# A change to a kernel

A Trainium2 kernel in raw Bass. Each change is traced through the code before it is run; then its result is given, and at the end why.

## The inputs

The reference program's inputs, by name, type and shape:

~~~text
L0_attn_inputs: float32 [32, 256, 128]
L0_attn_Wq: float32 [128, 64]
L0_attn_Wk: float32 [128, 64]
L0_attn_Wg1: float32 [128, 16]
L0_attn_Wg2: float32 [16, 64]
L0_attn_Wv: float32 [128, 128]
L0_attn_Wg: float32 [128, 128]
L0_attn_bg: float32 [128]
L0_attn_Wo: float32 [128, 128]
L0_ffn_gate_w: float32 [8, 128]
L0_ffn_w1: float32 [8, 128, 512]
L0_ffn_w2: float32 [8, 512, 128]
~~~

## The kernel

This version passes the check below. Parts that the changes do not touch are left out, as marked.

~~~python
from contextlib import ExitStack
import concourse.bass as bass
import numpy as np
from concourse import mybir
F32 = mybir.dt.float32
F32R = mybir.dt.float32r
BF16 = mybir.dt.bfloat16
I32 = mybir.dt.int32
U32 = mybir.dt.uint32
ALU = mybir.AluOpType
ACT = mybir.ActivationFunctionType
AX = mybir.AxisListType
P = 128
D = 128
H, DK, DV = 16, 4, 8
HK = H * DK
NB, L = 32, 256
TOKENS = NB * L
E, F = 8, 512
# ... lines 20 to 22 left out
UNIT = 512
TL = UNIT // P
UNITS = TOKENS // UNIT
XB = 4
G = 4
TS = 256
ST = TS // P
TILES = (2 * TOKENS - E) // TS + E
REGION = TOKENS + TS
RB = 4
DUMP = E * REGION
ROW = D + 3
F_DEST, F_EXPERT, F_DIFF = D, D + 1, D + 2
NOWHERE = 1.0e6
CG = 4
TT = TOKENS // P
GROUPS = TT // CG
RC = 8
class Step:
    def __init__(self, i, c, m=2):
        self.i, self.c, self.m = i, c, m
    def __add__(self, k):
        return Step(self.i, self.c + k, self.m)
    def __sub__(self, k):
        return Step(self.i, self.c - k, self.m)
    @property
    def n(self):
        return self.i * self.m + self.c
    def of(self, k):
        return self.c % k
    def turns(self, k):
        return self.i * (self.m // k) + self.c // k
    @property
    def par(self):
        return self.of(2)
    @property
    def half(self):
        return self.turns(2)
def wait(eng, sem, value):
    if isinstance(value, int) and value <= 0:
        return
    eng.wait_ge(sem, value)
def steps(eng, first, loop_from, loop_to, last, m, body):
    loop_to -= (loop_to - loop_from) % m
    for s in range(first, loop_from):
        body(Step(s // m, s % m, m), s)
    with eng.Fori(loop_from // m, loop_to // m) as i:
        for c in range(m):
            body(Step(i, c, m), None)
    for s in range(loop_to, last + 1):
# ... lines 73 to 80 stand in the diff
            return ctx.enter_context(nc.sbuf_tensor(name, shape, dt))
        def sb_twice(name, rounded, shape):
            with nc.sbuf_tensor(name, shape, F32) as first:
                pass
            return first, sb(rounded, shape, F32R)
        def sem(name):
            return ctx.enter_context(nc.semaphore(name))
        rows = nc.dram_tensor("expert_rows", (DUMP + TS, ROW), F32).ap()
        ybuf = nc.dram_tensor("expert_out", (2 * TOKENS, D), F32).ap()
# ... lines 90 to 106 stand in the diff
        tri_b = sb("tri_b", [P, 2, P], BF16)
        WK, WQ, WG, WD, WV = range(5)
        wx = sb("wx", [P, WV + G, P])
        wxp = sb("wxp", [P, 2, WV + G, P], F32R)
        wg1t = sb("wg1t", [16, P])
        wg2 = sb("wg2", [16, HK])
        eps = sb("eps", [P, 2])
# ... lines 114 to 120 stand in the diff
        soft = sb("soft", [P, UNIT])
        dec = sb("dec", [P, 2, UNIT])
        kv = sb("kv", [P, G, UNIT])
        state, state_r = sb_twice("state", "state_r", [P, 2, G, UNIT])
        gate = sb("gate", [P, 2, UNIT])
        osq = sb("osq", [P, UNIT])
# ... lines 127 to 129 left out
        on = sb("on", [P, 2, UNIT])
        go = sb("go", [P, UNIT])
        st6 = sb("st6", [P, TL, 6])
        mv = sb("mv", [P, TL, 2])
# ... lines 134 to 142 stand in the diff
        mask = sb("mask", [P, 2, TL + 1, E], BF16)
        sbase = sb("sbase", [P, TL, E])
# ... lines 145 to 151 stand in the diff
        padi = sb("padi", [P, E], I32)
        cnti = sb("cnti", [P, E], I32)
        cnts = sb("cnts", [P, E], I32)
# ... lines 155 to 173 left out
        y0 = state[:].rearrange("p u g (t d) -> p (u g) t d", d=D)
        y1 = w1s[:].rearrange("p r (t d) -> p r t d", d=D)
        cs6 = sb("cs6", [P, CG, 6])
# ... lines 177 to 180 left out
        const_in = sem("const_in")
        expert_in = sem("expert_in")
        dump_in = sem("dump_in")
        x_in = [sem(f"x_in{k}") for k in range(XB)]
        setup_pool = sem("setup_pool")
        setup_dve, late_dve = sem("setup_dve"), sem("late_dve")
# ... lines 187 to 193 stand in the diff
            sem(s) for s in ("abs_sb", "sexp_sb", "sln_sb", "lsd_sb", "dec_sb", "gate_sb"))
        kv_sb, scan_sb, qst_sb = sem("kv_sb"), sem("scan_sb"), sem("qst_sb")
        o_ps, osq_sb, hss_sb, hln_sb, hrs_sb, on_sb = (
            sem(s) for s in ("o_ps", "osq_sb", "hss_sb", "hln_sb", "hrs_sb", "on_sb"))
        on_t, go_sb, wo_ps = sem("on_t"), sem("go_sb"), sem("wo_ps")
# ... lines 199 to 205 stand in the diff
        scattered = [sem("scattered0"), sem("scattered1")]
        cnt_ps, tchain, pad_sb, table_sb, padded = (
            sem(s) for s in ("cnt_ps", "tchain", "pad_sb", "table_sb", "padded"))
        rows_in = [sem(f"rows_in{k}") for k in range(RB)]
        bx_ps, bx_sb, bw_sb = sem("bx_ps"), sem("bx_sb"), sem("bw_sb")
        h_ps, h_sb, yo_ps, yo_sb = (sem(s) for s in ("h_ps", "h_sb", "yo_ps", "yo_sb"))
        fth_sb, fchain, field_read = sem("fth_sb"), sem("fchain"), sem("field_read")
        returned = [sem(f"returned{k}") for k in range(RB)]
        y_in = [sem(f"y_in{k}") for k in range(RC)]
        ya_ps, yr_sb, cchain, cln_sb, crs_sb, csh_sb, co_sb, cl_sb = (
            sem(s) for s in ("ya_ps", "yr_sb", "cchain", "cln_sb", "crs_sb", "csh_sb", "co_sb", "cl_sb"))
# ... lines 217 to 223 stand in the diff
            eng.sem_inc(pool_passed if eng is nc.gpsimd else dve_passed, 1)
        @block.sync
        def _(sp):
            def load_x(s, k):
# ... lines 228 to 235 stand in the diff
            for k in range(1, XB):
                load_x(Step(0, k, XB), k)
            sp.dma_start(w1s[:], w1.rearrange("e d f -> d e f")).then_inc(expert_in, 16)
            for e in range(E):
                sp.dma_start(w2s[:, e], w2[e].rearrange("(t p) d -> p t d", p=P)).then_inc(expert_in, 16)
            sp.wait_ge(setup_pool, 4)
            sp.dma_start(rows[DUMP:DUMP + TS, :].rearrange("(p t) d -> p t d", p=P), padrow[:]).then_inc(dump_in, 16)
            steps(sp, XB, XB, UNITS, UNITS - 1, XB, load_x)
            sp.wait_ge(pad_sb, 1)
# ... lines 245 to 262 left out
            for r, q in enumerate(returned):
                sp.wait_ge(q, len(range(r, TILES, RB)) * ST * 16)
            yv = ybuf.rearrange("(c p t) d -> c p (t d)", c=2, p=P)
            def load_y(s):
                if s < GROUPS:
                    wait(sp, ya_ps if s > RC else yr_sb, max(s - RC, 1) if s >= RC else 0)
                    for c, buf in enumerate((y0, y1)):
                        sp.dma_start(buf[:, s % RC].rearrange("p t d -> p (t d)"),
                                     yv[c, :, s * CG * D:(s + 1) * CG * D]).then_inc(y_in[s % RC], 16)
# ... lines 272 to 278 stand in the diff
                load_y(s + RC)
                store(s)
            sp.wait_ge(stored, GROUPS * 16)
        @block.gpsimd
        def _(pool):
            nc.gpsimd.memset(padrow[:, :, 0:D], 0.0).then_inc(setup_pool, 1)
            nc.gpsimd.memset(padrow[:, :, F_DIFF:ROW], 0.0).then_inc(setup_pool, 1)
            nc.gpsimd.memset(padrow[:, :, F_DEST:F_DEST + 1], NOWHERE).then_inc(setup_pool, 1)
# ... lines 287 to 310 stand in the diff
                s = s - 2
                pool.wait_ge(yo_sb, (s.n + 1) * ST)
                settle(pool)
                for t in range(ST):
                    pool.indirect_dma_start(
                        out=ybuf, out_offset=bass.IndirectOffsetOnAxis(ap=fdst[:, s.of(RB), t:t + 1], axis=0),
                        in_=yo[:, s.of(RB), t, :], in_offset=None, bounds_check=2 * TOKENS - 1,
# ... lines 318 to 324 stand in the diff
        @block.scalar
        def _(act):
            nc.scalar.preload_act_table_set("natural_log_exp_and_others")
# ... lines 328 to 336 stand in the diff
                act.wait_ge(d_ps, s.n + 1)
                wait(act, dec_sb, s.n)
                nc.scalar.activation(soft[:], dbank, ACT.Abs).then_inc(abs_sb, 1)
            def softplus(s, k):
# ... lines 341 to 343 left out
                nc.scalar.activation(soft[:], soft[:], ACT.Exp, scale=-1.0).then_inc(sexp_sb, 1)
                act.wait_ge(sexp_sb, s.n + 1)
                nc.scalar.activation(soft[:], soft[:], ACT.Ln, bias=1.0).then_inc(sln_sb, 1)
# ... lines 347 to 380 left out
            def head_root(s, k):
                if has(k, 0, UNITS):
                    act.wait_ge(hss_sb, s.n + 1)
                    wait(act, on_sb, s.n)
                    root(hss[:], hln[:], hrs[:], eps[:, 1:2], hln_sb, hrs_sb, s.n)
            def layer_root(s, k):
                if has(k, 0, UNITS):
                    act.wait_ge(lchain, (s.n + 1) * 8)
                    wait(act, y_sb, s.n * TL)
                    root(mv[:, :, 1], lln[:], lrs[:], eps[:, 0:1], lln_sb, lrs_sb, s.n)
            def layer_apply(s, k):
# ... lines 392 to 442 stand in the diff
                if k == UNITS:
                    split_lead()
                softplus(s + 1, kn)
                layer_root(s - 1, k1)
            steps(act, *SA, body)
# ... lines 448 to 457 left out
            def weigh(s, k):
# ... lines 459 to 464 left out
                for t in range(ST):
                    nc.scalar.activation(yo[:, s.of(RB), t, :], ps[:, 5 + s.par, t * D:(t + 1) * D], ACT.Copy,
                                         scale=fw[:, s.of(RB), t:t + 1]).then_inc(yo_sb, 1)
# ... lines 468 to 479 left out
            def final_root(s):
                if s < GROUPS:
                    act.wait_ge(cchain, (s + 1) * (2 * CG))
                    wait(act, cl_sb, s - 1)
                    root(cmv[:, s % 2, :, 1], cln[:], crs[:, s % 2], eps[:, 0:1], cln_sb, crs_sb, s)
            def final_apply(s):
                if not 0 <= s < GROUPS:
# ... lines 487 to 493 stand in the diff
                final_root(s)
                final_apply(s - 1)
        @block.tensor
        def _(pe):
            pe.wait_ge(const_in, 16 * len(CONSTS))
            def turn(bank, src, tiles, done):
# ... lines 500 to 510 stand in the diff
                    if done is k_ps and m == 2:
                        pe.wait_ge(xrest_sb, s.n + 1)
                    mm = nc.tensor.matmul(bank, wxp[:, a, w, :], xt[:, s.par, b], start=(m == 0), stop=(m == 2))
                mm.then_inc(done, 1)
            def keys(s, k):
                if has(k, 0, UNITS):
                    pe.wait_ge(xt_sb, s.n + 1)
                    wait(pe, kv_sb, s.n * G)
# ... lines 519 to 531 left out
            def values(s, k, g):
                if has(k, 0, UNITS):
                    free = (k_sb, lsd_sb, q_sb, kv_sb)[g]
                    pe.wait_ge(free, s.n * G + 1 if g == 3 else s.n + 1)
                    project(s, vbank[g], WV + g, v_ps)
            def heads(s, k):
                if not has(k, 0, UNITS):
# ... lines 539 to 544 stand in the diff
                                              cen[:, g, :], start=(g == 0), stop=(g == G - 1))
                mm.then_inc(o_ps, 1)
# ... lines 547 to 587 stand in the diff
                    nc.tensor.matmul(pbank[:, t * E:], tri_b[:, 1, :], m[:, 0:(TL - t) * E],
                                     start=False, stop=False)
                for t in range(TL):
                    mm = nc.tensor.matmul(pbank[:, t * E:(t + 1) * E], tri_b[:, 1, :], m[:, TL * E:],
                                          start=False, stop=(t == TL - 1))
                mm.then_inc(pos_ps, 1)
# ... lines 594 to 626 stand in the diff
                    pe.wait_ge(rows_in[s.of(RB)], (s.turns(RB) + 1) * 16)
                    wait(pe, bx_sb, (s.n - 1) * 2)
                    turn(ps[:, 4 + 3 * s.par, :], lambda t: xl[:, s.of(RB), t, 0:D], ST, bx_ps)
            def hidden(s, k):
# ... lines 631 to 635 left out
                for f in range(FT):
                    for m, (a, b) in enumerate(PARTS):
                        mm = nc.tensor.matmul(ps[:, 2 * s.par + f // 2, (f % 2) * TS:(f % 2 + 1) * TS],
# ... lines 639 to 642 left out
            def outputs(s, k):
# ... lines 644 to 648 left out
                for t in range(ST):
                    for f in range(FT):
                        mm = nc.tensor.matmul(
# ... lines 652 to 657 left out
            def bodyb(s, k):
                k1, k2, kn = (None,) * 3 if k is None else (k - 1, k - 2, k + 1)
# ... lines 660 to 673 left out
        def _(dve):
# ... lines 675 to 690 left out
            dve.wait_ge(setup_dve, 7 + G)
            v.tensor_tensor(wxp[:, 1, 0:WV], wx[:, 0:WV], wxp[:, 0, 0:WV].bitcast(F32), ALU.subtract
                            ).then_inc(setup_dve, 1)
            def log_sigmoid_d(s, k):
                if has(k, 0, UNITS):
                    dve.wait_ge(sln_sb, s.n + 1)
                    v.scalar_tensor_tensor(out=soft[:], in0=dbank, scalar=0.0, in1=soft[:], op0=ALU.min,
                                           op1=ALU.subtract).then_inc(lsd_sb, 1)
# ... lines 699 to 705 stand in the diff
                    dve.wait_ge(w1hi_sb, n + 1)
                    v.tensor_tensor(w1lo[:, e:e + 2, :], w1s[:, e:e + 2, :], w1hi[:, e:e + 2, :].bitcast(F32),
                                    ALU.subtract).then_inc(w1lo_sb, 1)
            def keys_values(s, k, g):
                if has(k, 0, UNITS):
                    if g == 0:
                        dve.wait_ge(k_sb, s.n + 1)
                    dve.wait_ge(v_ps, s.n * G + g + 1)
                    wait(dve, scan_sb, (s.n - 1) * G + g + 1)
                    v.tensor_tensor(kv[:, g], vbank[g], ks[:, s.par], ALU.mult).then_inc(kv_sb, 1)
# ... lines 716 to 735 left out
            def head_apply(s, k):
                if has(k, 0, UNITS):
                    dve.wait_ge(hrs_sb, s.n + 1)
                    wait(dve, on_t, s.n - 1)
                    v.scalar_tensor_tensor(out=on[:, s.par].rearrange("p (h e) -> p h e", e=DV),
                                           in0=obank.rearrange("p (h e) -> p h e", e=DV), scalar=DV ** 0.5,
                                           in1=hrs[:].unsqueeze(2).to_broadcast([P, TL * H, DV]),
                                           op0=ALU.mult, op1=ALU.mult).then_inc(on_sb, 1)
            def apply_gate(s, k):
                if has(k, 0, UNITS):
                    dve.wait_ge(on_t, s.n + 1)
                    dve.wait_ge(gate_sb, s.n + 1)
                    wait(dve, wo_ps, s.n)
                    v.tensor_tensor(go[:], tbank, gate[:, s.par], ALU.mult).then_inc(go_sb, 1)
            def layer_stats(s, k):
                if not has(k, 0, UNITS):
# ... lines 752 to 758 stand in the diff
                    v.bn_aggr(mv[:, t, :], st6[:, t, :]).then_inc(lchain, 1)
            def layer_shift(s, k):
                if has(k, 0, UNITS):
                    dve.wait_ge(lrs_sb, s.n + 1)
                    wait(dve, y_sb, s.n * TL)
                    v.scalar_tensor_tensor(out=lsh[:], in0=mv[:, :, 0], scalar=-1.0, in1=lrs[:],
                                           op0=ALU.mult, op1=ALU.mult).then_inc(lsh_sb, 1)
# ... lines 766 to 775 stand in the diff
                dve.wait_ge(rchain, s.n * 9 + TL)
# ... lines 777 to 786 stand in the diff
                dve.wait_ge(rchain, s.n * 9 + 8)
# ... lines 788 to 793 stand in the diff
                dve.wait_ge(rchain, (s.n + 1) * 9)
                v.tensor_tensor(mask[:, s.par, 0:TL], oneh[:, :, 0, :], oneh[:, :, 1, :], ALU.add).then_inc(mask_sb, 1)
            def mask_sums(s, k):
                if not has(k, 0, UNITS):
                    return
                dve.wait_ge(mask_sb, s.n + 1)
                dve.wait_ge(carry_sb, s.n + 1)
                wait(dve, pos_ps, s.n)
                with nc.allow_low_precision(reason="counts up to TT are exact"):
                    v.tensor_reduce(mask[:, 1 - s.par, TL, :], mask[:, s.par].rearrange("p t e -> p e t"), AX.X,
                                    ALU.add).then_inc(carry_sb, 1)
            def slots(s, k):
                if not has(k, 0, UNITS):
                    return
                dve.wait_ge(pos_ps, s.n + 1)
                v.tensor_tensor(sbase[:], pbank.rearrange("p (t e) -> p t e", e=E),
                                iota_e[:, 1:2, :].to_broadcast([P, TL, E]), ALU.add).then_inc(schain, 1)
                dve.wait_ge(schain, s.n * 2 + 1)
                v.tensor_tensor(sprod[:], oneh[:], sbase[:].unsqueeze(2).to_broadcast([P, TL, 2, E]), ALU.mult
                                ).then_inc(schain, 1)
                dve.wait_ge(schain, s.n * 2 + 2)
                if k is None or k >= 2:
                    dve.wait_ge(scattered[s.par], s.half * (TL * 2 * 16))
# ... lines 817 to 859 stand in the diff
                n[0] += 1
                ins.then_inc(tchain, 1)
                dve.wait_ge(tchain, n[0])
            def over_t(a):
                return a.unsqueeze(1).to_broadcast([P, TILES, E])
# ... lines 865 to 872 stand in the diff
            link(v.scalar_tensor_tensor(out=tstep[:], in0=ntf[:], scalar=-float(TS), in1=iota_e[:, 3, :],
                                        op0=ALU.mult, op1=ALU.add))
            link(v.tensor_tensor(tge[:], over_e(iot[:]), over_t(tend[:]), ALU.is_ge))
            link(v.tensor_tensor(tgs[:], tge[:], over_t(tstep[:]), ALU.mult))
            v.tensor_reduce(texp[:], tge[:], AX.X, ALU.add).then_inc(tchain, 1)
# ... lines 878 to 881 left out
            v.tensor_scalar(row_i[:], trow[:], float(DUMP), None, ALU.min).then_inc(table_sb, 1)
# ... lines 883 to 922 left out
            def bodyb(s, k):
                kn = None if k is None else k + 1
                split_rows(s + 1, kn)
                copy_weights(s + 1, kn)
                fields(s, k)
            steps(dve, *SB, bodyb)
# ... lines 929 to 943 stand in the diff
                dve.wait_ge(yr_sb, s + 1)
# ... lines 945 to 951 stand in the diff
                dve.wait_ge(cchain, s * (2 * CG) + CG)
                wait(dve, csh_sb, s - 1)
                settle(dve)
                for t in range(CG):
                    v.bn_aggr(cmv[:, s % 2, t, :], cs6[:, t, :]).then_inc(cchain, 1)
            def final_shift(s):
# ... lines 958 to 960 left out
                wait(dve, co_sb, (s - 1) * (CG - 1))
                wait(dve, cl_sb, s - 1)
                v.scalar_tensor_tensor(out=csh[:, s % 2], in0=cmv[:, s % 2, :, 0], scalar=-1.0, in1=crs[:, s % 2],
                                       op0=ALU.mult, op1=ALU.mult).then_inc(csh_sb, 1)
# ... lines 965 to 969 left out
_OUT = (P, TT, D)
def kernel(L0_attn_inputs, L0_attn_Wq, L0_attn_Wk, L0_attn_Wg1, L0_attn_Wg2, L0_attn_Wv, L0_attn_Wg, L0_attn_bg,
           L0_attn_Wo, L0_ffn_gate_w, L0_ffn_w1, L0_ffn_w2):
    import concourse.bacc as _bacc
# ... lines 974 to 980 stand in the diff
    }
    head_of_row = np.tile(np.repeat(np.arange(H), DK), 2)
    j_of_row = np.repeat(np.arange(2), HK)
    head_of_col, dv_of_col = np.repeat(np.arange(H), DV), np.tile(np.arange(DV), H)
    same_head = head_of_row[:, None, None] == head_of_col[None, None, :]
    same_dv = (2 * np.arange(G)[None, :, None] + j_of_row[:, None, None]) == dv_of_col[None, None, :]
    center = (same_head * (same_dv - 1.0 / DV)).astype(f32)
    triangle = np.stack([np.triu(np.ones((P, P), f32), 1), np.ones((P, P), f32)], 1)
    steps_ = np.where(np.arange(E) < E - 1, REGION, 2 * DUMP)
    numbers = np.broadcast_to(np.stack([np.arange(E), np.arange(E) * REGION, np.ones(E), steps_]).astype(f32),
                              (P, 4, E))
    def beside(widths, *parts):
        parts = [np.asarray(a).reshape(P, n) for a, n in zip(parts, widths.values(), strict=True)]
        return np.ascontiguousarray(np.concatenate(parts, 1))
# ... lines 995 to 1003 stand in the diff
    out = nc.dram_tensor("out", _OUT, F32, kind="ExternalOutput").ap()
    build(nc, out=out, **aps)
    r = _run(nc, [arrays], core_ids=[0])
    return r.results[0]["out"].transpose(1, 0, 2).reshape(np.asarray(L0_attn_inputs).shape)
~~~

## The check

Each version is built for the chip and then run in the instruction-level simulator with its race detector on. The run must end, and the outputs must be finite and agree with the reference within bounds. A version can fail by a data race, a semaphore race, a deadlock, NaN or inf, wrong values, a read of memory that it has not written, or a refusal by the build. The simulator fills memory that was never written with NaN and refuses most reads of bytes that still belong to an earlier tile. The race detector takes semaphore waits and drains, with what follows from them, as order. Queue order serves between TensorE's matmuls and transposes, except in the row-tile case below; on another engine it does not order a compute instruction's write after an earlier compute instruction's read, whatever the distance. It also counts as data races, when nothing orders them, two engines on one PSUM bank and 32-partition quadrant, reads included; two matmuls from different row tiles of one tiling mode into one bank and quadrant; and two Pool instructions in which different Q7 cores both read or both write the same 16 partitions, the cores being counted from each operand's start partition. A wait on an engine's compute instruction covers its earlier compute instructions. Most reads of SBUF or PSUM bytes last written under another tensor's name are refused, padding included.

## Change 1, to the kernel above

~~~diff
--- before.py
+++ after.py
@@ -73,8 +73,9 @@
         body(Step(s // m, s % m, m), s)
 def has(s, k, count):
     return s is None or 0 <= s - k < count
-SETUP = {"ident": P, "Wg1": 16, "Wv": D, "bg": 1}
-OTHERS = {"center": G * P, "tri": 2 * P, "numbers": 4 * E, "Wo": D, "gate_w": E}
+DE = D + E
+SETUP = {"ident": P, "gate_w": E, "Wg1": 16, "Wv": D, "bg": 1}
+OTHERS = {"center": G * P, "tri": 2 * P, "numbers": 4 * E, "WoT": D, "Wo": D, "Wo_gate": E}
 def build(nc, x, projections, setup, others, Wg2, w1, w2, out):
     with ExitStack() as ctx:
         def sb(name, shape, dt=F32):
@@ -90,17 +91,20 @@
         ps = ctx.enter_context(nc.psum_tensor("ps", [P, 8, 512], F32))
         kbank, dbank, zbank, qbank = (ps[:, b, :] for b in range(4))
         vbank = (kbank, dbank, qbank, kbank)
-        tbank, obank, wbank = ps[:, 4, :], ps[:, 5, :], ps[:, 6, :]
-        lbank = ps[:, 7, 0:TL * E]
-        pbank = ps[:, 7, 64:64 + TL * E]
+        tbank, obank = ps[:, 4, :], ps[:, 5, :]
+        wrows = [ps[:, 6 + t // 2, t % 2 * DE:(t % 2 + 1) * DE] for t in range(TL)]
+        wbank, lbank = [w[:, 0:D] for w in wrows], [w[:, D:DE] for w in wrows]
+        pbank = obank[:, 0:TL * E]
         def columns(name, widths):
             whole, parts, at = sb(name, [P, sum(widths.values())]), [], 0
             for width in widths.values():
                 parts.append(whole[:, at:at + width])
                 at += width
             return whole, parts
-        setup_c, (idn, wg1, wv_c, bgc) = columns("setup_c", SETUP)
-        others_c, (cen, tri_f, iota_e, wo, gw) = columns("others_c", OTHERS)
+        setup_c, (idn, gw, wg1, wv_c, bgc) = columns("setup_c", SETUP)
+        others_c, (cen, tri_f, iota_e, wot, wo, wogw) = columns("others_c", OTHERS)
+        idn_gw = setup_c[:, 0:DE]
+        wo_wogw = others_c[:, sum(OTHERS.values()) - DE:]
         wv = wv_c.rearrange("p (g j h) -> p g j h", g=G, j=2)
         cen = cen.rearrange("p (g d) -> p g d", g=G)
         iota_e = iota_e.rearrange("p (n e) -> p n e", e=E)
@@ -114,7 +118,7 @@
         w1s, w1lo = sb_twice("w1s", "w1lo", [P, E, F])
         w1hi = sb("w1hi", [P, E, F], F32R)
         w2s = sb("w2s", [P, E, FT, D])
-        xs = sb("xs", [P, XB, TL, D])
+        xs = sb("xs", [P, XB, UNIT])
         xt = sb("xt", [P, 2, 2, UNIT], F32R)
         ks = sb("ks", [P, 2, UNIT])
         qs = sb("qs", [P, 2, UNIT])
@@ -134,9 +138,8 @@
         lln = sb("lln", [P, TL])
         lrs = sb("lrs", [P, TL])
         lsh = sb("lsh", [P, TL])
-        ys = sb("ys", [P, 2, TL, ROW])
-        yres = sb("yres", [P, TT, D])
-        yt = sb("yt", [P, UNIT])
+        yres = sb("yres", [P, TT, ROW])
+        diff = sb("diff", [P, TL])
         m8 = sb("m8", [P, TL, 8])
         i8 = sb("i8", [P, TL, 8], U32)
         oneh = sb("oneh", [P, TL, 2, E])
@@ -145,7 +148,6 @@
         sprod = sb("sprod", [P, TL, 2, E])
         slot = sb("slot", [P, 2, TL * 2], I32)
         dest_i = sb("dest_i", [P, TT], I32)
-        dest = sb("dest", [P, TT])
         padrow = sb("padrow", [P, ST, ROW])
         iot_i = sb("iot_i", [P, TILES], I32)
         iot = sb("iot", [P, TILES])
@@ -187,7 +189,7 @@
         pool_passed, dve_passed = sem("pool_passed"), sem("dve_passed")
         wg1t_ps = sem("wg1t_ps")
         wdec_ps = sem("wdec_ps")
-        xt_ps, xt_sb, xrest_sb = sem("xt_ps"), sem("xt_sb"), sem("xrest_sb")
+        xt_sb, xrest_sb = sem("xt_sb"), sem("xrest_sb")
         k_ps, d_ps, q_ps, z_ps, v_ps = (sem(s) for s in ("k_ps", "d_ps", "q_ps", "z_ps", "v_ps"))
         k_sb, q_sb = sem("k_sb"), sem("q_sb")
         abs_sb, sexp_sb, sln_sb, lsd_sb, dec_sb, gate_sb = (
@@ -199,7 +201,8 @@
         lchain, lln_sb, lrs_sb, lsh_sb, y_sb = (
             sem(s) for s in ("lchain", "lln_sb", "lrs_sb", "lsh_sb", "y_sb"))
         w1hi_sb, w1lo_sb = sem("w1hi_sb"), sem("w1lo_sb")
-        y_t, yt_sb, lg_ps, yres_sb = sem("y_t"), sem("yt_sb"), sem("lg_ps"), sem("yres_sb")
+        gw_ps, gw_sb, wogw_ps, diff_sb = (
+            sem(s) for s in ("gw_ps", "gw_sb", "wogw_ps", "diff_sb"))
         rchain, mask_sb = sem("rchain"), sem("mask_sb")
         carry_sb, pos_ps, schain, slot_sb, field_sb, ef_sb, dest_sb = (
             sem(s) for s in ("carry_sb", "pos_ps", "schain", "slot_sb", "field_sb", "ef_sb", "dest_sb"))
@@ -217,7 +220,7 @@
         ysum_sb, stored = sem("ysum_sb"), sem("stored")
         CONSTS = [(setup_c[:], setup), (wg2[:], Wg2), (wx[:, WK:WG + 1, :], projections), (others_c[:], others)]
         SET_UP = 8 + G
-        SA = (0, 4, UNITS - 2, UNITS + 1, 2)
+        SA = (0, XB, UNITS - 2, UNITS + 1, XB)
         SB = (0, 4, TILES - 1, TILES + 1, RB)
         block = ctx.enter_context(nc.Block())
         def settle(eng):
@@ -228,8 +231,7 @@
                 if not has(k, 0, UNITS):
                     return
                 wait(sp, wo_ps, s.n - XB + 1)
-                sp.dma_start(xs[:, s.of(XB)], x[bass.ds(s.n, 1)].rearrange("u p t d -> (u p) t d")
-                             ).then_inc(x_in[s.of(XB)], 16)
+                sp.dma_start(xs[:, s.of(XB)], x[bass.ds(s.n, 1)].rearrange("u p n -> (u p) n")).then_inc(x_in[s.of(XB)], 16)
             load_x(Step(0, 0, XB), 0)
             for dst, src in CONSTS:
                 sp.dma_start(dst, src).then_inc(const_in, 16)
@@ -272,7 +274,7 @@
             def store(s):
                 sp.wait_ge(co_sb, (s + 1) * (CG - 1))
                 sp.wait_ge(cl_sb, s + 1)
-                sp.dma_start(out[:, s * CG:(s + 1) * CG, :], yres[:, s * CG:(s + 1) * CG, :]).then_inc(stored, 16)
+                sp.dma_start(out[:, s * CG:(s + 1) * CG, :], yres[:, s * CG:(s + 1) * CG, 0:D]).then_inc(stored, 16)
             for s in range(RC):
                 load_y(s)
             for s in range(GROUPS):
@@ -287,24 +289,21 @@
             nc.gpsimd.memset(padrow[:, :, F_EXPERT:F_EXPERT + 1], -1.0).then_inc(setup_pool, 1)
             nc.gpsimd.iota(iot_i[:], [[1, TILES]], base=0, channel_multiplier=0).then_inc(setup_pool, 1)
             nc.gpsimd.iota(dest_i[:], [[1, TT]], base=TOKENS // 2, channel_multiplier=TT).then_inc(setup_pool, 1)
-            def scatter(s, k):
-                if not has(k, 0, UNITS):
-                    return
-                pool.wait_ge(y_sb, (s.n + 1) * TL)
-                pool.wait_ge(field_sb, s.n + 1)
-                pool.wait_ge(ef_sb, s.n + 1)
-                pool.wait_ge(dest_sb, s.n + 1)
-                pool.wait_ge(slot_sb, s.n + 1)
+            def scatter(s):
+                pool.wait_ge(y_sb, (s + 1) * TL)
+                pool.wait_ge(field_sb, s + 1)
+                pool.wait_ge(ef_sb, s + 1)
+                pool.wait_ge(dest_sb, 1)
+                pool.wait_ge(slot_sb, s + 1)
                 settle(pool)
                 for t in range(TL):
                     for c in range(2):
                         m = 2 * t + c
                         pool.indirect_dma_start(
-                            out=rows, out_offset=bass.IndirectOffsetOnAxis(ap=slot[:, s.par, m:m + 1], axis=0),
-                            in_=ys[:, s.par, t, :], in_offset=None).then_inc(scattered[s.par], 16)
-            def body(s, k):
-                scatter(s - 2, None if k is None else k - 2)
-            steps(pool, *SA, body)
+                            out=rows, out_offset=bass.IndirectOffsetOnAxis(ap=slot[:, s % 2, m:m + 1], axis=0),
+                            in_=yres[:, s * TL + t, :], in_offset=None).then_inc(scattered[s % 2], 16)
+            for s in range(UNITS):
+                scatter(s)
             def give_back(s, k):
                 if not has(k, 2, TILES):
                     return
@@ -318,7 +317,7 @@
                         oob_is_err=False).then_inc(returned[s.of(RB)], 16)
             steps(pool, *SB, give_back)
             for s in range(GROUPS):
-                last = yres[:, s * CG + CG - 1, :]
+                last = yres[:, s * CG + CG - 1, 0:D]
                 pool.wait_ge(csh_sb, s + 1)
                 nc.gpsimd.tensor_scalar(last, last, crs[:, s % 2, CG - 1:CG], csh[:, s % 2, CG - 1:CG],
                                         ALU.mult, ALU.add).then_inc(cl_sb, 1)
@@ -328,9 +327,9 @@
             act.wait_ge(const_in, 16 * len(CONSTS))
             def copy_xt(s, k):
                 if has(k, 0, UNITS):
-                    act.wait_ge(xt_ps, s.n + 1)
+                    act.wait_ge(x_in[s.of(XB)], (s.turns(XB) + 1) * 16)
                     wait(act, v_ps, (s.n - 1) * G)
-                    nc.scalar.activation(xt[:, s.par, 0], tbank, ACT.Copy).then_inc(xt_sb, 1)
+                    nc.scalar.activation(xt[:, s.par, 0], xs[:, s.of(XB)], ACT.Copy).then_inc(xt_sb, 1)
             def softplus_in(s, k):
                 if not has(k, 0, UNITS):
                     return
@@ -392,51 +391,33 @@
                 if not has(k, 0, UNITS):
                     return
                 act.wait_ge(lsh_sb, s.n + 1)
-                if k is None or k >= 2:
-                    act.wait_ge(scattered[s.par], s.half * (TL * 2 * 16))
-                    act.wait_ge(yres_sb, s.n - 1)
-                    act.wait_ge(y_t, s.n - 1)
                 for t in range(TL):
-                    nc.scalar.activation(ys[:, s.par, t, 0:D], wbank[:, t * D:(t + 1) * D], ACT.Identity,
-                                         bias=lsh[:, t:t + 1], scale=lrs[:, t:t + 1]).then_inc(y_sb, 1)
+                    nc.scalar.activation(yres[:, bass.ds(s.n * TL + t, 1), 0:D].rearrange("p a d -> p (a d)"),
+                                         wbank[t], ACT.Identity, bias=lsh[:, t:t + 1], scale=lrs[:, t:t + 1]
+                                         ).then_inc(y_sb, 1)
             def split_lead():
                 act.wait_ge(expert_in, 16 * (1 + E))
                 for e in range(0, E, 2):
                     nc.scalar.activation(w1hi[:, e:e + 2, :], w1s[:, e:e + 2, :], ACT.Copy).then_inc(w1hi_sb, 1)
-            def copy_yt(s, k):
-                if has(k, 0, UNITS):
-                    act.wait_ge(y_t, s.n + 1)
-                    wait(act, lg_ps, s.n)
-                    nc.scalar.activation(yt[:], tbank, ACT.Copy).then_inc(yt_sb, 1)
-            def keep_y(s, k):
-                if has(k, 0, UNITS):
-                    act.wait_ge(y_sb, (s.n + 1) * TL)
-                    nc.scalar.activation(yres[:, bass.ds(s.n * TL, TL), :], ys[:, s.par, :, 0:D],
-                                         ACT.Copy).then_inc(yres_sb, 1)
             def row_fields(s, k):
                 if not has(k, 0, UNITS):
                     return
                 act.wait_ge(rchain, s.n * 9 + 8)
-                if k is None or k >= 2:
-                    act.wait_ge(scattered[s.par], s.half * (TL * 2 * 16))
-                nc.scalar.activation(ys[:, s.par, :, F_DEST], dest[:, bass.ds(s.n * TL, TL)], ACT.Copy
-                                     ).then_inc(dest_sb, 1)
-                nc.scalar.activation(ys[:, s.par, :, F_EXPERT], i8[:, :, 0], ACT.Copy).then_inc(ef_sb, 1)
-            copy_xt(Step(0, 0), 0)
+                nc.scalar.activation(yres[:, bass.ds(s.n * TL, TL), F_EXPERT], i8[:, :, 0], ACT.Copy
+                                     ).then_inc(ef_sb, 1)
+            copy_xt(Step(0, 0, XB), 0)
             act.wait_ge(setup_dve, SET_UP)
             for stage in (copy_k, softplus_in, copy_q, softplus):
-                stage(Step(0, 0), 0)
+                stage(Step(0, 0, XB), 0)
             def body(s, k):
                 k1, k2, kn = (None,) * 3 if k is None else (k - 1, k - 2, k + 1)
                 decay_exp(s, k)
                 layer_apply(s - 2, k2)
                 square(s - 1, k1)
-                copy_yt(s - 2, k2)
                 head_root(s - 1, k1)
                 copy_xt(s + 1, kn)
                 gates(s, k)
                 copy_k(s + 1, kn)
-                keep_y(s - 2, k2)
                 softplus_in(s + 1, kn)
                 copy_q(s + 1, kn)
                 row_fields(s - 2, k2)
@@ -487,7 +468,7 @@
                     return
                 act.wait_ge(csh_sb, s + 1)
                 for t in range(CG - 1):
-                    row = yres[:, s * CG + t, :]
+                    row = yres[:, s * CG + t, 0:D]
                     nc.scalar.activation(row, row, ACT.Identity, bias=csh[:, s % 2, t:t + 1],
                                          scale=crs[:, s % 2, t:t + 1]).then_inc(co_sb, 1)
             for s in range(GROUPS + 1):
@@ -500,11 +481,6 @@
                 for t in range(tiles):
                     mm = nc.tensor.transpose(bank[:, t * P:(t + 1) * P], src(t), idn)
                 mm.then_inc(done, 1)
-            def turn_x(s, k):
-                if has(k, 0, UNITS):
-                    pe.wait_ge(x_in[s.of(XB)], (s.turns(XB) + 1) * 16)
-                    wait(pe, yt_sb, s.n - 2)
-                    turn(tbank, lambda t: xs[:, s.of(XB), t, :], TL, xt_ps)
             PARTS = ((0, 0), (1, 0), (0, 1))
             def project(s, bank, w, done):
                 for m, (a, b) in enumerate(PARTS):
@@ -539,6 +515,8 @@
                     return
                 pe.wait_ge(qst_sb, (s.n + 1) * G)
                 wait(pe, on_sb, s.n)
+                if k is None or k >= 2:
+                    pe.wait_ge(schain, (s.n - 2) * 2 + 1)
                 for t in range(TL):
                     for g in range(G):
                         mm = nc.tensor.matmul(obank[:, t * P:(t + 1) * P], state[:, s.par, g, t * P:(t + 1) * P],
@@ -547,41 +525,29 @@
             def turn_o(s, k):
                 if has(k, 0, UNITS):
                     pe.wait_ge(on_sb, s.n + 1)
-                    wait(pe, yt_sb, s.n)
-                    wait(pe, xrest_sb, s.n + 3 if k is None else min(s.n + 3, UNITS))
+                    wait(pe, go_sb, s.n)
                     turn(tbank, lambda t: on[:, s.par, t * P:(t + 1) * P], TL, on_t)
             def residual(s, k):
                 if has(k, 0, UNITS):
                     wait(pe, y_sb, s.n * TL)
-                    nc.tensor.matmul(wbank, idn, xs[:, s.of(XB)].rearrange("p t d -> p (t d)"),
-                                     start=True, stop=False)
+                    wait(pe, rchain, s.n * 9)
+                    for t in range(TL):
+                        nc.tensor.matmul(wrows[t], xs[:, s.of(XB), t * P:(t + 1) * P], idn_gw,
+                                         start=(t % 2 == 0), stop=False, skip_group_check=True)
             def project_o(s, k):
                 if not has(k, 0, UNITS):
                     return
                 pe.wait_ge(go_sb, s.n + 1)
                 for t in range(TL):
-                    mm = nc.tensor.matmul(wbank[:, t * P:(t + 1) * P], go[:, t * P:(t + 1) * P], wo,
-                                          start=False, stop=(t == TL - 1))
+                    mm = nc.tensor.matmul(wrows[t], go[:, t * P:(t + 1) * P], wo_wogw,
+                                          start=False, stop=(t % 2 == 1), skip_group_check=True)
                 mm.then_inc(wo_ps, 1)
-            def turn_y(s, k):
-                if has(k, 0, UNITS):
-                    pe.wait_ge(y_sb, (s.n + 1) * TL)
-                    pe.wait_ge(go_sb, s.n + 1)
-                    turn(tbank, lambda t: ys[:, s.par, t, 0:D], TL, y_t)
-            def logits(s, k):
-                if not has(k, 0, UNITS):
-                    return
-                pe.wait_ge(yt_sb, s.n + 1)
-                wait(pe, schain, s.n * 2)
-                for t in range(TL):
-                    mm = nc.tensor.matmul(lbank[:, t * E:(t + 1) * E], yt[:, t * P:(t + 1) * P], gw,
-                                          start=True, stop=True)
-                mm.then_inc(lg_ps, 1)
             def positions(s, k):
                 if not has(k, 0, UNITS):
                     return
                 pe.wait_ge(mask_sb, s.n + 1)
                 wait(pe, carry_sb, s.n + 1)
+                pe.wait_ge(on_sb, s.n + 2 if k is None else min(s.n + 2, UNITS))
                 m = mask[:, s.par].rearrange("p t e -> p (t e)")
                 nc.tensor.matmul(pbank, tri_b[:, 0, :], m[:, 0:TL * E], start=True, stop=False)
                 for t in range(1, TL):
@@ -594,33 +560,33 @@
             nc.tensor.transpose(tbank[0:16, 0:P], wg1, idn).then_inc(wg1t_ps, 1)
             pe.wait_ge(setup_dve, 1)
             nc.tensor.matmul(obank[:, 0:HK], wg1t[:], wg2[:], start=True, stop=True).then_inc(wdec_ps, 1)
-            turn_x(Step(0, 0, XB), 0)
+            nc.tensor.matmul(ps[:, 6, 0:E], tri_f[:, P:2 * P], gw, start=True, stop=True).then_inc(gw_ps, 1)
             pe.wait_ge(setup_dve, SET_UP)
             for stage in (keys, decays, gate_inputs, queries):
                 stage(Step(0, 0, XB), 0)
             pe.wait_ge(setup_dve, SET_UP + 1)
             values(Step(0, 0, XB), 0, 0)
+            pe.wait_ge(gw_sb, 1)
+            nc.tensor.matmul(ps[:, 7, 0:E], wot, gw, start=True, stop=True).then_inc(wogw_ps, 1)
+            pe.wait_ge(gw_sb, 2)
             def body(s, k):
                 k1, k2, kn = (None,) * 3 if k is None else (k - 1, k - 2, k + 1)
                 values(s, k, 1)
-                turn_y(s - 2, k2)
                 values(s, k, 2)
                 values(s, k, 3)
-                turn_x(s + 1, kn)
-                logits(s - 2, k2)
-                residual(s - 1, k1)
                 keys(s + 1, kn)
                 turn_o(s - 1, k1)
+                positions(s - 2, k2)
                 decays(s + 1, kn)
                 gate_inputs(s + 1, kn)
                 queries(s + 1, kn)
-                positions(s - 2, k2)
+                residual(s - 1, k1)
                 project_o(s - 1, k1)
                 values(s + 1, kn, 0)
                 heads(s, k)
             steps(pe, 0, XB, UNITS - 2, UNITS + 1, XB, body)
             pe.wait_ge(carry_sb, UNITS + 1)
-            nc.tensor.matmul(obank[:, 0:E], tri_b[:, 1, :], mask[:, UNITS % 2, TL, :], start=True, stop=True
+            nc.tensor.matmul(kbank[:, 0:E], tri_b[:, 1, :], mask[:, UNITS % 2, TL, :], start=True, stop=True
                              ).then_inc(cnt_ps, 1)
             def turn_rows(s, k):
                 if has(k, 0, TILES):
@@ -699,7 +665,7 @@
             def split_x(s, k):
                 if has(k, 0, UNITS):
                     dve.wait_ge(xt_sb, s.n + 1)
-                    v.tensor_tensor(xt[:, s.par, 1], tbank, xt[:, s.par, 0].bitcast(F32), ALU.subtract
+                    v.tensor_tensor(xt[:, s.par, 1], xs[:, s.of(XB)], xt[:, s.par, 0].bitcast(F32), ALU.subtract
                                     ).then_inc(xrest_sb, 1)
             def split_rest():
                 for n, e in enumerate(range(0, E, 2)):
@@ -752,7 +718,7 @@
                     return
                 dve.wait_ge(wo_ps, s.n + 1)
                 for t in range(TL):
-                    v.bn_stats(st6[:, t, :], wbank[:, t * D:(t + 1) * D]).then_inc(lchain, 1)
+                    v.bn_stats(st6[:, t, :], wbank[t]).then_inc(lchain, 1)
                 dve.wait_ge(lchain, s.n * 8 + TL)
                 settle(dve)
                 for t in range(TL):
@@ -766,10 +732,11 @@
             def top_logits(s, k):
                 if not has(k, 0, UNITS):
                     return
-                dve.wait_ge(lg_ps, s.n + 1)
+                dve.wait_ge(wo_ps, s.n + 1)
+                wait(dve, diff_sb, s.n)
                 settle(dve)
                 for t in range(TL):
-                    v.max(m8[:, t, :], lbank[:, t * E:(t + 1) * E]).then_inc(rchain, 1)
+                    v.max(m8[:, t, :], lbank[t]).then_inc(rchain, 1)
             def top_experts(s, k):
                 if not has(k, 0, UNITS):
                     return
@@ -777,10 +744,8 @@
                 wait(dve, ef_sb, s.n)
                 settle(dve)
                 for t in range(TL):
-                    v.max_index(i8[:, t, :], m8[:, t, :], lbank[:, t * E:(t + 1) * E]).then_inc(rchain, 1)
-                if k is None or k >= 2:
-                    dve.wait_ge(scattered[s.par], s.half * (TL * 2 * 16))
-                v.tensor_tensor(ys[:, s.par, :, F_DIFF], m8[:, :, 1], m8[:, :, 0], ALU.subtract).then_inc(field_sb, 1)
+                    v.max_index(i8[:, t, :], m8[:, t, :], lbank[t]).then_inc(rchain, 1)
+                v.tensor_tensor(diff[:], m8[:, :, 1], m8[:, :, 0], ALU.subtract).then_inc(diff_sb, 1)
             def one_hots(s, k):
                 if not has(k, 0, UNITS):
                     return
@@ -788,6 +753,12 @@
                 v.tensor_tensor(oneh[:], iota_e[:, 0:1, :].unsqueeze(1).to_broadcast([P, TL, 2, E]),
                                 i8[:, :, 0:2].unsqueeze(3).to_broadcast([P, TL, 2, E]),
                                 ALU.is_equal).then_inc(rchain, 1)
+            def row_diff(s, k):
+                if has(k, 0, UNITS):
+                    dve.wait_ge(diff_sb, s.n + 1)
+                    dve.wait_ge(lrs_sb, s.n + 1)
+                    v.tensor_tensor(yres[:, bass.ds(s.n * TL, TL), F_DIFF], diff[:], lrs[:], ALU.mult
+                                    ).then_inc(field_sb, 1)
             def masks(s, k):
                 if not has(k, 0, UNITS):
                     return
@@ -817,43 +788,49 @@
                 with nc.allow_low_precision(reason="whole numbers"):
                     v.tensor_reduce(slot[:, s.par], sprod[:].rearrange("p t c e -> p (t c) e"), AX.X, ALU.add
                                     ).then_inc(slot_sb, 1)
-            split_x(Step(0, 0), 0)
+            split_x(Step(0, 0, XB), 0)
+            dve.wait_ge(gw_ps, 1)
+            v.scalar_tensor_tensor(out=gw, in0=ps[:, 6, 0:E], scalar=-1.0 / D, in1=gw, op0=ALU.mult, op1=ALU.add
+                                   ).then_inc(gw_sb, 1)
             v.tensor_tensor(wxp[:, 1, WV:], wx[:, WV:], wxp[:, 0, WV:].bitcast(F32), ALU.subtract
                             ).then_inc(setup_dve, 1)
             v.memset(mask[:, 0, TL, :], 0.0).then_inc(carry_sb, 1)
             v.tensor_copy(tri_b[:].rearrange("p a q -> p (a q)"), tri_f).then_inc(late_dve, 1)
             dve.wait_ge(setup_pool, 6)
             v.tensor_copy(iot[:], iot_i[:]).then_inc(late_dve, 1)
-            v.tensor_copy(dest[:], dest_i[:]).then_inc(late_dve, 1)
+            v.tensor_copy(yres[:, :, F_DEST], dest_i[:]).then_inc(dest_sb, 1)
+            dve.wait_ge(wogw_ps, 1)
+            v.tensor_copy(wogw, ps[:, 7, 0:E]).then_inc(gw_sb, 1)
             def body(s, k):
                 k1, k2, kn = (None,) * 3 if k is None else (k - 1, k - 2, k + 1)
                 log_sigmoid_d(s, k)
                 layer_shift(s - 2, k2)
                 keys_values(s, k, 0)
                 scan(s, k, 0)
+                one_hots(s - 2, k2)
                 keys_values(s, k, 1)
                 product(s, k, 0)
                 head_sum(s - 1, k1)
                 keys_values(s, k, 2)
                 scan(s, k, 1)
                 keys_values(s, k, 3)
+                row_diff(s - 2, k2)
                 product(s, k, 1)
                 split_x(s + 1, kn)
                 if k == UNITS + 1:
                     split_rest()
-                top_logits(s - 2, k2)
+                masks(s - 2, k2)
                 head_apply(s - 1, k1)
-                top_experts(s - 2, k2)
                 scan(s, k, 2)
-                one_hots(s - 2, k2)
+                mask_sums(s - 2, k2)
                 product(s, k, 2)
                 scan(s, k, 3)
-                masks(s - 2, k2)
                 apply_gate(s - 1, k1)
+                slots(s - 2, k2)
                 product(s, k, 3)
-                mask_sums(s - 2, k2)
-                slots(s - 2, k2)
                 layer_stats(s - 1, k1)
+                top_logits(s - 1, k1)
+                top_experts(s - 1, k1)
             steps(dve, *SA, body)
             n = [0]
             def link(ins):
@@ -865,8 +842,8 @@
             def over_e(a):
                 return a.unsqueeze(2).to_broadcast([P, TILES, E])
             dve.wait_ge(cnt_ps, 1)
-            v.tensor_tensor(padi[:], obank[:, 0:E], iota_e[:, 1, :], ALU.add).then_inc(pad_sb, 1)
-            link(v.tensor_scalar(cnti[:], obank[:, 0:E], float(TS - 1), None, ALU.add))
+            v.tensor_tensor(padi[:], kbank[:, 0:E], iota_e[:, 1, :], ALU.add).then_inc(pad_sb, 1)
+            link(v.tensor_scalar(cnti[:], kbank[:, 0:E], float(TS - 1), None, ALU.add))
             link(v.tensor_scalar(cnts[:], cnti[:], TS.bit_length() - 1, None, ALU.arith_shift_right))
             link(v.tensor_copy(ntf[:], cnts[:]))
             link(v.tensor_tensor_scan(tend[:], iota_e[:, 2, :], ntf[:], 0.0, ALU.mult, ALU.add))
@@ -929,15 +906,15 @@
             def final_add(s):
                 if s >= GROUPS:
                     return
-                group = yres[:, s * CG:(s + 1) * CG, :].rearrange("p t d -> p (t d)")
+                group = yres[:, s * CG:(s + 1) * CG, 0:D]
                 if s == 0:
                     dve.wait_ge(y_in[0], 32)
                     v.tensor_tensor(y0[:, 0], y0[:, 0], y1[:, 0], ALU.add).then_inc(ysum_sb, 1)
                     dve.wait_ge(ysum_sb, 1)
-                    v.tensor_tensor(group, group, y0[:, 0].rearrange("p t d -> p (t d)"), ALU.add).then_inc(yr_sb, 1)
+                    v.tensor_tensor(group, group, y0[:, 0], ALU.add).then_inc(yr_sb, 1)
                 else:
                     dve.wait_ge(ya_ps, s)
-                    v.tensor_tensor(group, ps[:, s % 4, :], group, ALU.add).then_inc(yr_sb, 1)
+                    v.tensor_tensor(group, ps[:, s % 4, :].rearrange("p (t d) -> p t d", d=D), group, ALU.add).then_inc(yr_sb, 1)
             def final_stats(s):
                 if not 0 <= s < GROUPS:
                     return
@@ -945,7 +922,7 @@
                 wait(dve, cchain, s * (2 * CG))
                 settle(dve)
                 for t in range(CG):
-                    v.bn_stats(cs6[:, t, :], yres[:, s * CG + t, :]).then_inc(cchain, 1)
+                    v.bn_stats(cs6[:, t, :], yres[:, s * CG + t, 0:D]).then_inc(cchain, 1)
             def final_aggr(s):
                 if not 0 <= s < GROUPS:
                     return
@@ -974,7 +951,7 @@
     from concourse.bass_utils import run_bass_kernel_spmd as _run
     f32 = np.float32
     arrays = {
-        "x": np.ascontiguousarray(np.asarray(L0_attn_inputs).reshape(UNITS, TL, P, D).transpose(0, 2, 1, 3)),
+        "x": np.ascontiguousarray(np.asarray(L0_attn_inputs).reshape(UNITS, UNIT, D).transpose(0, 2, 1)),
         "Wg2": np.ascontiguousarray(L0_attn_Wg2),
         "w1": np.ascontiguousarray(L0_ffn_w1),
         "w2": np.ascontiguousarray(L0_ffn_w2),
@@ -995,9 +972,9 @@
     Wk, Wq = np.asarray(L0_attn_Wk), np.asarray(L0_attn_Wq)
     arrays["projections"] = np.ascontiguousarray(np.stack(
         [np.concatenate([Wk, Wk], 1), np.concatenate([Wq, Wq], 1), np.asarray(L0_attn_Wg)], 1))
-    arrays["setup"] = beside(SETUP, np.eye(P, dtype=f32), L0_attn_Wg1,
+    arrays["setup"] = beside(SETUP, np.eye(P, dtype=f32), np.asarray(L0_ffn_gate_w).T, L0_attn_Wg1,
                              np.asarray(L0_attn_Wv).reshape(D, H, G, 2).transpose(0, 2, 3, 1), L0_attn_bg)
-    arrays["others"] = beside(OTHERS, center, triangle, numbers, L0_attn_Wo, np.asarray(L0_ffn_gate_w).T)
+    arrays["others"] = beside(OTHERS, center, triangle, numbers, np.asarray(L0_attn_Wo).T, L0_attn_Wo, np.zeros((P, E), f32))
     nc = _bacc.Bacc("TRN2", target_bir_lowering=False, num_devices=1)
     aps = {n: nc.dram_tensor(n, a.shape, mybir.dt.from_np(a.dtype), kind="ExternalInput").ap()
            for n, a in arrays.items()}
~~~

### Trace

1. The diff, hunk by hunk.
- SETUP gains "gate_w" after "ident"; OTHERS gains "WoT" and "Wo_gate" and loses "gate_w".
- PSUM: `wrows` are 136-column rows, two in each of banks 6 and 7; `lbank[t]` is the last 8 columns of a row; `pbank` moves to bank 5, columns 0..31, inside `obank`.
- `xs` holds x transposed, `[P, XB, UNIT]`; `ys`, `yt`, `dest`, `xt_ps`, `y_t`, `yt_sb`, `lg_ps`, `yres_sb` go; `yres` becomes `[P, TT, ROW]`; `diff` and `gw_ps`, `gw_sb`, `wogw_ps`, `diff_sb` come.
- SA becomes (0, 4, 14, 17, 4) with UNITS = 16.
- Pool scatters unrolled from `yres`; ACT writes `yres` directly; PE drops turn_x, turn_y, logits; DVE moves routing one stage earlier.
- `cnt_ps` moves from bank 5 to `kbank`; the final stage slices `yres[..., 0:D]`; the host transposes x.

2. Loop ranges. `steps` with first 0, loop_from 4, loop_to 14, m 4: `loop_to -= (14-4) % 4` gives 12, so two trips cover 4..11, then 12..17 are unrolled. Step 17 runs `s - 2` = 15. In the loop k is None and `has` is true: s-2 runs 2..9 and s+1 runs 5..12, all below 16. `s.par` and `s.of(XB)` are static with m = 4. A step of c-2 = -2 gives Python modulo 2, and `n` = 4i-2. `turns(4)` = i + (-1). All hold.

3. Layout. idn is columns 0..127 and gw 128..135, so `idn_gw = setup_c[:, 0:DE]` is contiguous. OTHERS ends "Wo": D, "Wo_gate": E, so its last 136 columns are `[wo | wogw]`. Row t has 136 fp32 columns; the second ends at 272 of 512, inside one bank.

4. Mathematics. Transposed `xs[:, :, t*P:(t+1)*P]` is [d, token]; matmul gives x·[I | gw], token by row. project_o adds go·[Wo | Wo gw]: `wogw` comes from matmul(wot, gw) with wot = Wo.T, hence Wo @ gw. gw is centred with `tri_f[:, P:2*P]`, all ones: column sums over d, times -1/128, added. Layer norm with mean removed and rstd: logits = lrs * (h @ gw_centred). `lrs` is positive, so the top order is kept, and row_diff multiplies by lrs. Does a scale such as D**0.5 hide in `root`? Unseen; `layer_apply` uses lrs as the scale itself, so lrs is the true rstd. Then is gw, shaped by `np.asarray(L0_ffn_gate_w).T` reshaped (P, 8), as before? Yes.

5. Setup order. gw_ps matmul writes bank 6 and has waited const_in. DVE waits gw_ps 1, writes gw, gw_sb 1. PE waits gw_sb 1, writes bank 7, wogw_ps. DVE copies, gw_sb 2. PE waits 2, then its loop. Deadlock? PE between needs setup_dve SET_UP and SET_UP+1. DVE's seven-plus-G wait and the `wxp[:, 1, 0:WV]` split lie before `split_x`; `split_x(Step 0)` needs xt_sb from ACT, which needs only x_in. `wxp[:, 1, WV:]` comes after gw_ps, already issued by PE. `values(0, 0, 0)` waits k_sb from ACT. ACT waits setup_dve SET_UP (8+G). The increments before it stand in omitted lines: wait 7+G, then one more gives 8+G = SET_UP; the next gives SET_UP+1. Closed. dve's `setup_pool, 6` is reached by four memsets plus two iotas.

6. Late semaphore. late_dve loses one increment (dest copy). Its waiters: turn-up in omitted lines? The only printed increments are tri_b and iot. A wait for late_dve 3 would hang; the printed code shows no wait on it. positions reads tri_b on PE, and mask_sb from DVE follows that copy in the queue, and a wait covers earlier instructions. The `iot` readers are on DVE.

7. ACT and x. copy_xt waits x_in and `v_ps, (n-1)*G`, covering reads of xt of parity n (unit n-2). split_x reads xs after xt_sb. xs refill: load_x waits `wo_ps, s.n - 3`, meaning unit n-4 finished project_o, hence residual on PE. But ACT and DVE read xs too: copy_xt(n-4) and split_x(n-4). Does wo_ps cover them? keys of unit n-4 wait xt_sb n-3 and, inside project, `xrest_sb, s.n + 1`; wo_ps is later on PE. Closed. The x_in semaphore: four loads each, one per slot, the next load gated by the last. Fine.

8. PE body at steady step s: values(s,1..3); keys(s+1); turn_o(s-1); positions(s-2); decays, gate_inputs, queries(s+1); residual(s-1); project_o(s-1); values(s+1,0); heads(s).
DVE body: log_sigmoid, layer_shift(s-2), kv0, scan0, one_hots(s-2), kv1, product0, head_sum(s-1), kv2, scan1, kv3, row_diff(s-2), product1, split_x(s+1), masks(s-2), head_apply(s-1), scan2, mask_sums(s-2), product2, scan3, apply_gate(s-1), slots(s-2), product3, layer_stats(s-1), top_logits, top_experts(s-1).
positions(s-2) waits mask_sb (s-1), carry_sb s-1, and on_sb s (unit s-1 head_apply). These do not need PE later than turn_o(s-1), itself waiting on_sb s. keys(s+1) waits xt_sb s+2 and its project waits xrest_sb s+2, by split_x(s+1). split_x comes after product1, scan1, kv3: kv3 needs v_ps of values(s,3), issued before. values(s,3) waits `kv_sb, n*4+1`, which kv0 gives. Good. mask_sums waits mask_sb, carry_sb s-1, `pos_ps, s-2`: earlier unit. positions(s-2) waits `carry_sb, s-1`: initial memset gives 1, mask_sums of units 0..s-3 give s-2 more, total s-1. Fine. slots(s-2) waits pos_ps s-1; PE reaches it after turn_o. apply_gate(s-1) waits on_t s, from turn_o, and gate_sb. product waits on q_sb and scan_sb, unaffected. heads(s) waits qst (s+1)*G at the end of PE's step, and DVE's product3 precedes layer_stats(s-1), which waits wo_ps s from project_o(s-1): earlier than heads. No cycle.

9. ACT body: decay_exp(s), layer_apply(s-2), square(s-1), head_root(s-1), copy_xt(s+1), gates(s), ..., row_fields(s-2), softplus, layer_root(s-1). layer_apply(s-2) waits lsh_sb from layer_shift(s-2), which waits lrs_sb from layer_root(s-2) in ACT step s-1. row_fields waits `rchain, (s-2)*9+8`, top_experts(s-2) in DVE step s-1. Fine. ACT square needs o_ps of heads(s-1). Fine.

10. PSUM banks. Bank 5: heads(s) writes after `on_sb, s` and `schain, (s-2)*2+1`, i.e. slots(s-2) read pbank. At s = k = 2: schain >= 1. Other bank-5 users: square (ACT) reads before hss and on_sb in turn; head_apply reads; positions after on_sb(s-1) and slots of s-3 — is that covered? heads(s-1) on PE waited schain (s-3)*2+1. Closed. At positions(15), k = 17: min(17, 16) = 16. At k = 16, positions(14) waits on_sb 16, from head_apply(15) at DVE step 16. Fine. `square` reads obank before head_apply by semaphores, and slots(s-2) reads bank 5 while square(s) waits heads(s). square(s-1) precedes hss and thus on_sb. DVE head_apply vs ACT square: chained.11. Banks 6 and 7. residual(s-1) waits `y_sb, (s-1)*4`, so layer_apply(s-2) has read, and `rchain, (s-1)*9`, whose ninth is one_hots(s-2), queued after all lbank reads. ACT's layer_apply(s-2) waits lsh_sb, from layer_shift(s-2), which stands on DVE after top_experts(s-2); so ACT and DVE do not read one bank together. DVE reads wait wo_ps. Closed both ways. Bank 4: turn_o waits `go_sb, s.n`, the last DVE read of tbank; ACT no longer reads it.

12. Accumulation bits. `start=(t % 2 == 0)`: t = 0 clears bank 6 and writes columns 0..135; t = 1 finds clear bits at 136..271 and overwrites. The PSUM page of the Trainium skill allows exactly this: the first flag only on the first matmul in the bank, later groups on disjoint columns. project_o then adds everywhere. Old gw data in columns 0..7 is overwritten.

13. Same-engine reuse on DVE. m8: top_logits waits `diff_sb, s.n`, after the last max_index and subtract. diff: the next write comes after `rchain, n*9+TL`, queued behind row_diff of the unit before. i8: same wait covers one_hots; ef_sb covers ACT. oneh: one_hots(s-2) waits rchain of top_experts(s-2), queued behind slots(s-3). lrs: layer_root(s-1) waits lchain of layer_stats(s-1), queued behind row_diff(s-2). mask carry row: `dve.wait_ge(carry_sb, s.n + 1)`, and `wait(dve, pos_ps, s.n)` for PE's read.

14. Does ef_sb close a cycle? top_experts(s-1) waits row_fields(s-2), in ACT step s, after copy_q(s+1); that needs queries(s+1), which precede residual(s-1) on PE. No dependence on top_experts(s-1).

15. `yres` rows: 0:D by y_sb, F_DIFF by field_sb, F_EXPERT by ef_sb, F_DEST by dest_sb 1. scatter waits all four plus slot_sb, so no column is read unwritten. slot reuse waits `scattered`, with half = 1 for unit 2 at i = 1, c = -2: 2 - 1 = 1. yres slots are never reused, so the dropped waits guarded nothing else. final_add runs after SP's `returned` waits.

16. kbank for counts: last reader is kv3 of unit 15, before carry_sb 17. Phase B's hidden writes bank 0; rows_in must follow the row table, after `padi` and `cnti` have read. The row loads' waits are left out.

17. Shapes. `yres[:, ds(.,1), 0:D].rearrange("p a d -> p (a d)")` merges a size-1 dim of step 131 with 128 elements; with one step it is representable, though the builder's handling is not shown. `group` is [P,4,128] strided, matched by `y0[:, 0]` and the rearranged bank. Space: yres grows 768 bytes, constants 544, diff 16; ys (4192), yt (2048) and dest (256) go. It shrinks.

18. Weighing. No printed line leaves a race, stall or wrong number. The riskiest new access is positions writing `pbank` inside bank 5 beside heads, square and head_apply; it is closed by `pe.wait_ge(on_sb, s.n + 2 ...)` and, for the next heads, `pe.wait_ge(schain, (s.n - 2) * 2 + 1)`. Residual doubts are an unseen late_dve wait, the size-1 merge, and near-tie routing under the reordered sums. The forecast is a pass.

Verdict before the run: it passes the check (chance of passing: 80 in 100).

### Result

The version passed the check.

## Why change 1 passed

A near version failed with a data race:

~~~text
PsumBankConflict: PSUM bank conflict (core 0): DVE READ(ps) and the earlier PE WRITE(ps) both use PSUM bank 5, partitions 0-31, and nothing orders them: the earlier instruction is PE instruction #965 and engine DVE is only synchronized with PE instructions through #964.
Prior Instruction I-3319 :  PE Matmult wait:S[carry_sb]>=17 out=[dt.float32@ps_set+2560:[[4096, 128], [1, 8]]] in=[dt.bfloat16@mask_set+32:[[80, 128], [1, 8]], dt.bfloat16@tri_b_set+128:[[256, 128], [1, 128]]] start_tensor_calc=True stop_tensor_calc=True tile_size=(128, 128) tile_position=(0, 0)  update:S[cnt_ps]++1
[cut]
~~~

From that version to this one:

~~~diff
--- before.py
+++ after.py
@@ -587,5 +587,5 @@
             steps(pe, 0, XB, UNITS - 2, UNITS + 1, XB, body)
             pe.wait_ge(carry_sb, UNITS + 1)
-            nc.tensor.matmul(obank[:, 0:E], tri_b[:, 1, :], mask[:, UNITS % 2, TL, :], start=True, stop=True
+            nc.tensor.matmul(kbank[:, 0:E], tri_b[:, 1, :], mask[:, UNITS % 2, TL, :], start=True, stop=True
                              ).then_inc(cnt_ps, 1)
             def turn_rows(s, k):
@@ -843,6 +843,6 @@
                 return a.unsqueeze(2).to_broadcast([P, TILES, E])
             dve.wait_ge(cnt_ps, 1)
-            v.tensor_tensor(padi[:], obank[:, 0:E], iota_e[:, 1, :], ALU.add).then_inc(pad_sb, 1)
-            link(v.tensor_scalar(cnti[:], obank[:, 0:E], float(TS - 1), None, ALU.add))
+            v.tensor_tensor(padi[:], kbank[:, 0:E], iota_e[:, 1, :], ALU.add).then_inc(pad_sb, 1)
+            link(v.tensor_scalar(cnti[:], kbank[:, 0:E], float(TS - 1), None, ALU.add))
             link(v.tensor_scalar(cnts[:], cnti[:], TS.bit_length() - 1, None, ALU.arith_shift_right))
             link(v.tensor_copy(ntf[:], cnts[:]))
~~~

The change moves `pbank` into bank 5 as `obank[:, 0:TL * E]`, so `slots` now reads the bank that the count matmul used to write.

The tail is the tight place. The count matmul waits `pe.wait_ge(carry_sb, UNITS + 1)`, which is 17. `mask_sums(15)` gives that increment, and `slots(15)` stands after it on DVE. PE may therefore start the count while `slots(15)` still reads `pbank`.

The near version wrote `obank[:, 0:E]`. Its message names that matmul: PE #965, offset 2560 = 5 × 512, bank 5. It says DVE is synchronized through #964 only. The DVE reader is cut off. It is likely the first instruction of `slots(15)`, whose `pos_ps` wait covers `positions(15)`; the `padi` read waits `cnt_ps`, so it is ordered.

This version writes `kbank[:, 0:E]`, in bank 0. Its last DVE reader is `keys_values(15)` with g = 3, queued in step 15, before `mask_sums(15)` in step 17, so the wait covers it.

The rule is the check's and the PSUM page's: two engines may not use one bank and quadrant at once, whatever the columns. In the kernel before the change the count also used `obank`, but `pbank` lay in bank 7, and the last DVE read of bank 5, `head_apply(15)`, came before carry 17.

The trace in hindsight. Step 16 decided it: `kbank` is free before carry 17. It never said why bank 5 would fail, and step 18 named `positions` as the riskiest access.

Step 5 is false where it says ACT "needs only x_in": `act.wait_ge(const_in, 16 * len(CONSTS))` stands first, so both are needed; no cycle follows. Step 1 is too wide in "DVE moves routing one stage earlier": only `top_logits` and `top_experts` move to `s - 1`; `one_hots`, `masks`, `mask_sums` and `slots` stay at `s - 2`. Step 10 is false for the last unit where it covers `positions` against `slots` of s-3 by `heads(s-1)`: `heads(16)` does not run. There the `mask_sb` wait of `positions(15)` gives the order, since `masks(15)` is queued on DVE after `slots(14)`. Step 15 is false in "`yres` slots are never reused": the final stage rewrites columns 0:D of every row in place, though later.

The `late_dve` doubt (step 6), the size-1 merge (step 17) and the routing under reordered sums (step 18) are settled for the simulator. The SET_UP count, the scale inside `root` and the phase B row loads rested on left-out lines. A chip run is not run.

To carry over. When a PSUM tile moves into another bank, recheck every later writer of that bank, one-off matmuls after the loop included, against the tile's last reader. A semaphore raised by an instruction queued ahead of that reader does not cover it.
